# A change to a kernel

A Trainium2 kernel in raw Bass. Each change is traced through the code before it is run; then its result is given, and at the end why.

## The inputs

From the reference program:

~~~python
kernel_name = 'mk_adaln_d2_jaxref_r8_0a9a56'
~~~

The reference program's inputs, by name, type and shape:

~~~text
L0_attn_x: float32 [4, 512, 128]
L0_attn_Wqkv: float32 [384, 128]
L0_attn_Wout: float32 [128, 128]
L0_attn_bout: float32 [128]
L0_ffn_rms_w: float32 [128]
L0_ffn_gate_w: float32 [8, 128]
L0_ffn_W1: float32 [8, 128, 512]
L0_ffn_b1: float32 [8, 512]
L0_ffn_W2: float32 [8, 512, 128]
L0_ffn_b2: float32 [8, 128]
L0_c: float32 [4, 128]
L0_wmod: float32 [128, 768]
L1_attn_past_states: float32 [2, 1, 256, 128]
L1_attn_Wq: float32 [128, 128]
L1_attn_bq: float32 [128]
L1_attn_Wk: float32 [128, 128]
L1_attn_bk: float32 [128]
L1_attn_Wv: float32 [128, 128]
L1_attn_bv: float32 [128]
L1_attn_Wo: float32 [128, 128]
L1_attn_bo: float32 [128]
L1_attn_Wrq: float32 [128, 128]
L1_attn_brq: float32 [128]
L1_attn_Wrk: float32 [128, 128]
L1_attn_brk: float32 [128]
L1_attn_Wrv: float32 [128, 128]
L1_attn_brv: float32 [128]
L1_attn_Wg: float32 [256, 128]
L1_attn_bg: float32 [128]
L1_ffn_Wg: float32 [128, 8]
L1_ffn_W1: float32 [8, 128, 512]
L1_ffn_W3: float32 [8, 128, 512]
L1_ffn_W2: float32 [8, 512, 128]
L1_c: float32 [4, 128]
L1_wmod: float32 [128, 768]
~~~

## The kernel

This version passes the check below. Parts that the changes do not touch are left out, as marked.

~~~python
from contextlib import ExitStack
import concourse.bass as bass
from concourse import mybir
F32 = mybir.dt.float32
F32R = mybir.dt.float32r
BF16 = mybir.dt.bfloat16
I32 = mybir.dt.int32
U32 = mybir.dt.uint32
ALU = mybir.AluOpType
ACT = mybir.ActivationFunctionType
AX = mybir.AxisListType
NB, NT, D, H, DH = 4, 16, 128, 16, 8
F, E = 512, 8
SCALE = DH ** -0.5
HI = -4096
QKW = 1040
BR = {"qkv": (0, 384), "o0": (384, 128), "o1": (512, 128), "rq": (640, 128), "rkv": (768, 256), "g": (1024, 128)}
NBR = 1152
SLOTS = (NT + E - 1, 2 * NT + E - 1)
def call(method, *args, **kw):
    return method, args, kw
class Queues:
    ENGINES = ("pe", "dve", "act", "pool", "sp")
    def __init__(self, nc, ctx):
        self.nc, self.ctx = nc, ctx
        self.items = {e: [] for e in self.ENGINES}
        self.sems = {e: ctx.enter_context(nc.semaphore("s_" + e)) for e in self.ENGINES}
        self.count = {}
    def put(self, eng, fn, *waits, sig=True):
        if sig:
            self.count[eng] = self.count.get(eng, 0) + 1
        self.items[eng].append((flat(waits), fn, eng if sig else None, 1))
        return (eng, self.count.get(eng, 0))
    def dma(self, eng, sem, fn, *waits):
        if sem not in self.sems:
            self.sems[sem] = self.ctx.enter_context(self.nc.semaphore("d_" + sem))
        self.count[sem] = self.count.get(sem, 0) + 16
        self.items[eng].append((flat(waits), fn, sem, 16))
        return (sem, self.count[sem])
    def now(self, *engs):
        return [(e, self.count[e]) for e in engs if self.count.get(e)]
# ... lines 42 to 57 left out
def flat(waits):
    out = []
    for w in waits:
        if isinstance(w, list):
            out += flat(w)
        elif w is not None:
            out.append(w)
    return out
def drive(*gens):
    play({0: list(gens)}, [])
def play(starts, later):
    active, n = [], 0
    while active or later or any(k >= n for k in starts):
        active += starts.get(n, []) + later
        later.clear()
        for g in list(active):
            try:
                next(g)
            except StopIteration:
                active.remove(g)
        n += 1
def slow(g):
    for _ in g:
        yield
        yield
def program(nc, d):
    with ExitStack() as ctx:
        Q = Queues(nc, ctx)
        base = (nc.sbuf_base + 63) // 64 * 64
        top = [base]
        def at(name, shape, dt, off):
            return nc.alloc_sbuf_tensor_at(name, shape, dt, offset=off)
        def sb(name, shape, dt=F32):
            n = 4 if dt != BF16 else 2
            for s in shape[1:]:
                n *= s
            off = top[0]
            top[0] = (off + n + 63) // 64 * 64
            return at(name, shape, dt, off)
        def ps(name, n):
            return ctx.enter_context(nc.psum_tensor(name, [128, n], F32))
# ... lines 99 to 105 left out
        ones2 = sb("ones2", [2, 128], F32R)
# ... lines 107 to 130 left out
        W2 = sb("W2", [128, E, 4, D])
        wmod = [at(f"wmod{l}", [128, 768], F32, fw0 + 3072 * l) for l in range(2)]
        scb = at("scb", [128, 8, 128], F32, fw0 + 6144)
        maskf = at("maskf", [128, 128], F32, fw0 + 10240)
        brf = at("brf", [2, NBR], F32, fw0 + 10752)
        brh = at("brh", [2, NBR], F32, fw0 + 10752 + 4 * NBR)
        zero = at("zero", [128, 128], F32, fw0 + 10752 + 8 * NBR)
        RKbd = at("RKbd", [128, 4, 4, 512], F32R, fw0)
        att0 = top[0]
        QK = [sb(f"QK{i}", [128, 4, QKW]) for i in range(2)]
# ... lines 141 to 147 left out
        M = [sb(f"M{i}", [128, 4, 4, 2]) for i in range(2)]
        R = sb("R", [128, 4, 4])
# ... lines 150 to 156 left out
        RV = sb("RV", [128, 4, H, 32])
# ... lines 158 to 173 left out
        carry = sb("carry", [128, NT + 1, E])
        cmp = sb("cmp", [128, E, NT])
        tiles = sb("tiles", [128, E])
        cum = sb("cum", [128, E])
        basee = sb("basee", [128, E])
        pick = sb("pick", [128, NT, E])
        posf = sb("posf", [128, NT])
        pos = [sb(f"pos{i}", [128, NT], U32) for i in range(2)]
        ecmp = sb("ecmp", [1, SLOTS[1], E])
        eidf = sb("eidf", [1, SLOTS[1]])
        eid = sb("eid", [1, SLOTS[1]], I32)
        W3 = sb("W3", [128, E, F])
        Xs_off = top[0]
        Xs = sb("Xs", [128, SLOTS[1], D])
        XsT = [sb(f"XsT{i}", [128, 4, 128]) for i in range(3)]
        w1d = [sb(f"w1d{i}", [128, F]) for i in range(2)]
        w3d = [sb(f"w3d{i}", [128, F]) for i in range(2)]
        w2d = [sb(f"w2d{i}", [128, 4, D]) for i in range(2)]
        b1d = [sb(f"b1d{i}", [2, F], F32R) for i in range(2)]
        b2d = [sb(f"b2d{i}", [2, D], F32R) for i in range(2)]
        hbuf = [sb(f"hbuf{i}", [128, 4, 128]) for i in range(2)]
        gbuf = [sb(f"gbuf{i}", [128, 512]) for i in range(2)]
        Yt = [sb(f"Yt{i}", [128, D]) for i in range(4)]
        b1r = sb("b1r", [2, E, F], F32R)
        b2r = sb("b2r", [2, E, D], F32R)
        ffn_end = top[0]
        bf = at("bf", [2, E * F], F32, Xs_off)
        Xs2 = at("Xs2", [2, E * F], F32, Xs_off + 16384)
        G = [at(f"G{i}", [128, NT, D], F32, Xs_off + 8192 * i) for i in range(2)]
        assert ffn_end <= att_end
        Xd = [nc.dram_tensor(f"Xd{l}", (SLOTS[l] * 128, D), F32, kind="Internal").ap() for l in range(2)]
        Yd = [nc.dram_tensor(f"Yd{l}", (SLOTS[l] * 128, D), F32, kind="Internal").ap() for l in range(2)]
        ld = {}
        def load(key, out, src, *w):
            ld[key] = Q.dma("sp", "ld_" + key, call(nc.sync.dma_start, out, src), *w)
        load("c", cT[:, :], d["cT"])
        load("wm0", wmod[0][:, :], d["wmod0"])
        for b in range(NB):
            load(f"x{b}", x[:, 4 * b:4 * b + 4, :], d["x"][b].rearrange("(t p) n -> p t n", p=128))
        load("id", ident[:, :], d["ident"])
        load("mask", maskf[:, :], d["mask"])
        load("wqkv0", wqkv[0][:, :], d["wqkv0"])
        load("wo0", wo[0][:, :], d["wo0"])
# ... lines 217 to 225 left out
        load("wg", wg[:, :, :], d["wg"].rearrange("(c p) n -> p c n", p=128))
        t_ones = Q.put("pool", call(nc.gpsimd.memset, ones2[:, :].bitcast(F32), 1.0))
        t_zero = Q.put("pool", call(nc.gpsimd.memset, zero[:, :], 0.0))
        for l in range(2):
            ld["zero", l] = Q.dma("sp", f"zero{l}", call(
                nc.sync.dma_start, Xd[l].rearrange("(s p) n -> p s n", p=128),
                zero[:, :].unsqueeze(1).broadcast_to([128, SLOTS[l], D])), t_zero)
        def two_rows(out, src, tmp, *w):
            h = Q.put("dve", call(nc.vector.tensor_scalar, tmp.bitcast(I32), src.bitcast(I32), HI, None,
                                  ALU.bitwise_and), ld["cols2"], *w)
            lo = Q.put("dve", call(nc.vector.tensor_tensor, src, src, tmp, ALU.subtract), h)
            lo = Q.put("dve", call(nc.vector.tensor_scalar, src, src, cols2[:, 1:2], None, ALU.mult), lo)
            return Q.put("dve", call(nc.vector.scalar_tensor_tensor, out, tmp, cols2[:, 0:1], src, ALU.mult, ALU.add),
                         lo)
        t_brow = two_rows(brow[:, :], brf[:, :], brh[:, :], ld["brow"])
        t_z = {}
        for i in range(2):
# ... lines 243 to 250 left out
        t_onesm = Q.put("pool", call(nc.gpsimd.memset, onesm, 1.0))
        t_idb = Q.put("dve", call(nc.vector.tensor_copy, identb[:, :], ident[:, :]), ld["id"])
        t_mkb = Q.put("dve", call(nc.vector.tensor_copy, maskb[:, :], maskf[:, :]), ld["mask"])
        S = {"misc": [], "pv": [], "mx": [[], []], "st": [[], []], "E": [[] for _ in range(4)],
             "xh": [], "hT": [], "oT": [], "Ksb": [[], []], "Kbd": [[t_z["kbd", i]] for i in range(3)],
             "Qa": [[], []], "Qb": [[], []], "PVs": [[], []], "M": [[], []], "R": [],
             "QK": [[t_z["qk", i]] for i in range(2)], "V": [[t_z["v", i]] for i in range(2)],
             "Ot": [[] for _ in range(4)], "outs": [[], []], "outT": [[], []], "ei": 0, "mi": 0, "si": 0}
        def pe(fn, *w, sig=False):
            return Q.put("pe", fn, *w, sig=sig)
        def dve(fn, *w):
            return Q.put("dve", fn, *w)
        def act(fn, *w):
            return Q.put("act", fn, *w)
        def pool(fn, *w):
            return Q.put("pool", fn, *w)
        def transposes(src, n, *w):
            for t in range(n):
                tok = pe(call(nc.tensor.transpose, misc[:, t * 128:(t + 1) * 128], src(t), ident[:, :]),
                         S["misc"], ld["id"], *w, sig=(t == n - 1))
            return tok
# ... lines 272 to 309 left out
        def ln_stats(waits, eps):
            tok = []
            for t in range(NT):
                tok.append(dve(call(nc.vector.bn_stats, stats[:, t, :], x[:, t, :]), waits(t)))
            for t in range(NT):
                a = dve(call(nc.vector.bn_aggr, mv[:, t, :], stats[:, t, :]), tok[t], S.get("mv"))
            a = dve(call(nc.vector.tensor_scalar, rstd[:, :, :], mv[:, :, 1:2], eps, None, ALU.add), a)
            a = act(call(nc.scalar.activation, rstd[:, :, :], rstd[:, :, :], ACT.Sqrt), a)
            return dve(call(nc.vector.reciprocal, rstd[:, :, :], rstd[:, :, :]), a)
        def split_q(buf, src, n, waits):
            q = QK[buf]
            def v(o):
                return q[:, 0:n, 0:512].rearrange("p t (h r) -> p t h r", r=32)[:, :, :, o:o + 8]
# ... lines 323 to 353 left out
                def qk(o, t=t):
                    return q[:, t, :].rearrange("p (two n) -> p two n", two=2)[:, :, 0:512] \
                        .rearrange("p two (h r) -> p two h r", r=32)[:, :, :, o:o + 8]
# ... lines 357 to 390 left out
        def qprep(u):
            kind, k, b, g = units[u]
            i, q = u % 2, QK[k % 2]
            tok = transposes(lambda t: q[:, t, g * 128:(g + 1) * 128], 4, S["rdy", k])
            S["qa", u] = act(call(nc.scalar.activation, Qa[i][:, :], misc[:, :], ACT.Copy), tok, S["Qa"][i])
            S["misc"] = [S["qa", u]]
            yield
# ... lines 398 to 433 left out
                def col(c, mc=mc, p=p):
                    return mc[:, :, :, 24 + 2 * p + c]
# ... lines 436 to 469 left out
            def finish(p, tok):
                a = act(call(nc.scalar.activation, PVs[p][:, :], pv[:, :], ACT.Copy), tok, S["PVs"][p])
                S["pv"] = [a]
                later.append(finish2(p, a, p == 1 and rec))
# ... lines 474 to 533 left out
        def all_of(k):
            return [S["o", k, g] for g in range(4)]
        def residual(l, b, src, w, which):
            gm = modB[l][b][:, which * 128:(which + 1) * 128].unsqueeze(1).broadcast_to([128, 4, 128])
            tmp = oT[:, :].rearrange("p (t n) -> p t n", t=4)
            a = dve(call(nc.vector.tensor_tensor, tmp, src.rearrange("p (t n) -> p t n", t=4), gm, ALU.mult),
                    w, t_modB[l][b])
            xx = x[:, 4 * b:4 * b + 4, :]
            return a, dve(call(nc.vector.tensor_tensor, xx, xx, tmp, ALU.add), a)
        def project(lhs, wt, bias, waits):
            for t in range(4):
                sl = slice(t * 128, (t + 1) * 128)
                pe(call(nc.tensor.matmul, misc[:, sl], ones2[:, :], brs[bias], start=True, stop=False),
                   S["misc"], t_ones, t_brow)
                for n, (lt, w) in enumerate(zip(lhs, wt)):
                    tok = pe(call(nc.tensor.matmul, misc[:, sl], lt[:, sl], w, start=False,
                                                                        stop=(n == len(lhs) - 1)),
                             waits, sig=(t == 3 and n == len(lhs) - 1))
            return tok
        def epi0(b, k):
            o = Ot[k % 4]
            tok = transposes(lambda t: o[:, t, :], 4, all_of(k))
            S["Ot"][k % 4] = [tok]
            a = act(call(nc.scalar.activation, oT[:, :], misc[:, :], ACT.Copy), tok, S["oT"])
            S["misc"] = [a]
            yield
            tok = project([oT], [wo[0][:, :]], "o0", [a, ld["wo0"]])
            a, z = residual(0, b, misc[:, :], [tok], 0)
            S["misc"] = [a]
            S["oT"] = [z]
            S["x", b] = z
        def epi_self(b, k, k2):
            o, p = Ot[k % 4], b % 2
            tok = transposes(lambda t: o[:, t, :], 4, all_of(k))
            S["Ot"][k % 4] = [tok]
            a = act(call(nc.scalar.activation, oT[:, :], misc[:, :], ACT.Copy), tok, S["oT"])
            S["misc"] = [a]
            yield
            tok = project([oT], [wo[1][:, :]], "o1", [a, ld["wo1"]])
            S["oT"] = [tok]
            a = act(call(nc.scalar.activation, outs[p][:, :], misc[:, :], ACT.Copy), tok, S["outs"][p])
            S["misc"] = [a]
            yield
            tok = transposes(lambda t: outs[p][:, t * 128:(t + 1) * 128], 4, a)
            a2 = act(call(nc.scalar.activation, outT[p][:, :], misc[:, :], ACT.Copy), tok, S["outT"][p])
            S["misc"] = [a2]
            S["out", b] = [a, a2]
            yield
            tok = project([outT[p]], [wrq[:, :]], "rq", [a2, ld["wrq"]])
            a, r = split_q(k2 % 2, misc[:, :], 4, [tok] + S["QK"][k2 % 2])
            S["misc"] = [a]
            S["QK"][k2 % 2] = list(r)
            S["rdy", k2] = r
        def epi_rec(b, k):
            o, p = Ot[k % 4], b % 2
            tok = transposes(lambda t: o[:, t, :], 4, all_of(k))
            a = act(call(nc.scalar.activation, oT[:, :], misc[:, :], ACT.Copy, scale=0.5), tok, S["oT"])
            S["misc"] = [a]
            yield
            tok = project([outT[p], oT], [wg[:, 0, :], wg[:, 1, :]], "g", [a, S["out", b], ld["wg"]])
            S["outT"][p] = [tok]
            a = act(call(nc.scalar.activation, oT[:, :], misc[:, :], ACT.Tanh, scale=0.5), tok)
            S["misc"] = [a]
            yield
            a = dve(call(nc.vector.tensor_scalar, oT[:, :], oT[:, :], 0.5, 0.5, ALU.mult, ALU.add), a)
            of = o[:, :, :].rearrange("p t n -> p (t n)")
            m = dve(call(nc.vector.scalar_tensor_tensor, of, of, 0.5, outs[p][:, :], ALU.mult, ALU.subtract),
                    all_of(k), S["out", b], tok)
            a = pool(call(nc.gpsimd.tensor_tensor, oT[:, :], oT[:, :], of, ALU.mult), a, m)
            S["Ot"][k % 4] = [a]
            a = pool(call(nc.gpsimd.tensor_tensor, oT[:, :], oT[:, :], outs[p][:, :], ALU.add), a)
            S["outs"][p] = [a]
            yield
# ... lines 607 to 610 left out
        def pipeline(prep):
            starts = {}
            for u in range(len(units)):
                for step, g in ((16 * u + 2, kprep(u)), (16 * u + 6, qprep(u)), (16 * u + 10, front(u)),
                                (16 * u + 32, back(u))):
                    starts.setdefault(step, []).append(g)
            for step, g in prep:
                starts.setdefault(step, []).append(slow(g))
            play(starts, later)
        lnt = ln_stats(lambda t: ld[f"x{t // 4}"], 1e-5)
        units[:] = [("L0", b, b, g) for b in range(NB) for g in range(4)]
        drive(prep_qkv(0, 0, 0, lnt))
        pipeline([(64 * b - 24, prep_qkv(0, b, b, lnt)) for b in range(1, NB)]
                 + [(64 * b + 106, epi0(b, b)) for b in range(NB)])
        def ffn(l):
            every = Q.now("pe", "dve", "act", "pool", "sp")
            ns = SLOTS[l]
            xw = [S["x", b] for b in range(NB)]
            if l == 0:
                t1 = Q.dma("sp", "bf", call(nc.sync.dma_start, bf[:, :], d["b1"]), every)
                t1 = two_rows(b1r[:, :, :].rearrange("p e f -> p (e f)"), bf[:, :], Xs2[:, :], t1)
                t2 = Q.dma("sp", "bf", call(nc.sync.dma_start, bf[:, 0:E * D], d["b2"]), t1)
                t_b = two_rows(b2r[:, :, :].rearrange("p e f -> p (e f)"), bf[:, 0:E * D], Xs2[:, 0:E * D], t2)
                wld = [ld["w1"], ld["w2"], t_b]
            else:
                wld = []
                for key, out, src in (("l1w1", W1[:, :, :], d["L1W1"].rearrange("e p f -> p e f")),
                                      ("l1w3", W3[:, :, :], d["L1W3"].rearrange("e p f -> p e f")),
                                      ("l1w2", W2[:, :, :, :].rearrange("p e c n -> p (e c) n"),
                                       d["L1W2"].rearrange("e (c p) n -> p (e c) n", p=128))):
                    wld.append(Q.dma("sp", "ld_" + key, call(nc.sync.dma_start, out, src), every))
            lnt = ln_stats(lambda t: xw, 1e-5)
            for n in range(NT):
                a = dve(call(nc.vector.tensor_scalar, fh[:, n, :], x[:, n, :], mv[:, n, 0:1], rstd[:, n, :],
                             ALU.subtract, ALU.mult), lnt, every)
            S["mv"] = [a]
            for b in range(NB):
                f4 = fh[:, 4 * b:4 * b + 4, :]
                cb = modB[l][b][:, 384:512].unsqueeze(1).broadcast_to([128, 4, 128])
                sbm = modB[l][b][:, 256:384].unsqueeze(1).broadcast_to([128, 4, 128])
                m = dve(call(nc.vector.tensor_tensor, f4, f4, cb, ALU.mult), a, t_modB[l][b])
                m = dve(call(nc.vector.tensor_tensor, f4, f4, sbm, ALU.add), m)
            a = m
            if l == 0:
                f = None
                for n in range(NT):
                    f = act(call(nc.scalar.activation, fsq[:, :], fh[:, n, :], ACT.Square, accum_out=ms[:, n:n + 1]),
                            a, every, f)
                f = dve(call(nc.vector.tensor_scalar, ms[:, :], ms[:, :], 1.0 / D, 1e-6, ALU.mult, ALU.add), f)
                f = act(call(nc.scalar.activation, ms[:, :], ms[:, :], ACT.Sqrt), f)
                f = dve(call(nc.vector.reciprocal, ms[:, :], ms[:, :]), f)
                for n in range(NT):
                    a = dve(call(nc.vector.tensor_scalar, fh[:, n, :], fh[:, n, :], ms[:, n:n + 1], None, ALU.mult), f)
            for b in range(NB):
                tok = transposes(lambda t, b=b: fh[:, 4 * b + t, :], 4, a)
                dst = xnT[:, b * 512:(b + 1) * 512]
                if l == 0:
                    z = dve(call(nc.vector.tensor_scalar, dst, misc[:, :], rmsw[:, 0:1], None, ALU.mult), tok,
                            ld["rms"])
                else:
                    z = act(call(nc.scalar.activation, dst, misc[:, :], ACT.Copy), tok, every)
                S["misc"] = [z]
            for n in range(NT):
                tok = pe(call(nc.tensor.matmul, misc[:, n * 8:n * 8 + 8], xnT[:, n * 128:(n + 1) * 128],
                              gate_w[l][:, :], start=True, stop=True), z, S["misc"], ld[f"gw{l}"], sig=(n == NT - 1))
            a = dve(call(nc.vector.tensor_copy, lg[:, :, :], misc[:, 0:128].rearrange("p (n e) -> p n e", e=8)), tok)
            S["misc"] = [a]
# ... lines 678 to 683 left out
            def col(t, i):
                return t[:, :, i:i + 1].broadcast_to([128, NT, E])
            top_k = l + 1
            for i in range(top_k):
                c = dve(call(nc.vector.tensor_tensor, hot[i][:, :, :], io, col(ixf, i), ALU.is_equal), g, ld["iotas"])
            if l == 0:
                members = hot[0]
            else:
                members = both
                c = dve(call(nc.vector.tensor_tensor, both[:, :, :], hot[0][:, :, :], hot[1][:, :, :], ALU.add), c)
            flat2 = members[:, :, :].rearrange("p n e -> p (n e)")
            pe(call(nc.tensor.matmul, misc[:, 0:128], tri[:, :], flat2, start=True, stop=True), c, S["misc"], ld["tri"])
            tok = pe(call(nc.tensor.matmul, misc[:, 128:256], onesm, flat2, start=True, stop=True), t_onesm, sig=True)
            a = dve(call(nc.vector.tensor_copy, rank[:, :, :], misc[:, 0:128].rearrange("p (n e) -> p n e", e=E)), tok)
            a = dve(call(nc.vector.tensor_copy, tot[:, :, :], misc[:, 128:256].rearrange("p (n e) -> p n e", e=E)), tok)
            S["misc"] = [a]
            z = dve(call(nc.vector.memset, carry[:, 0, :], 0.0))
            for n in range(NT):
                z = dve(call(nc.vector.tensor_tensor, carry[:, n + 1, :], carry[:, n, :], tot[:, n, :], ALU.add), z, a)
            cnt = carry[:, NT, :].unsqueeze(2).broadcast_to([128, E, NT])
            steps = iotas[:, 8:8 + NT].unsqueeze(1).broadcast_to([128, E, NT])
            z = dve(call(nc.vector.tensor_tensor, cmp[:, :, :], cnt, steps, ALU.is_gt), z)
            z = dve(call(nc.vector.tensor_reduce, tiles[:, :], cmp[:, :, :], AX.X, ALU.add), z)
            z = dve(call(nc.vector.tensor_copy, cum[:, 0:1], tiles[:, 0:1]), z)
            for i in range(1, E):
                z = dve(call(nc.vector.tensor_tensor, cum[:, i:i + 1], cum[:, i - 1:i], tiles[:, i:i + 1], ALU.add), z)
            ecum = z
            z = dve(call(nc.vector.tensor_tensor, basee[:, :], cum[:, :], tiles[:, :], ALU.subtract), z)
            z = dve(call(nc.vector.tensor_scalar, basee[:, :], basee[:, :], 128.0, None, ALU.mult), z)
            z = dve(call(nc.vector.tensor_tensor, rank[:, :, :], rank[:, :, :], carry[:, 0:NT, :], ALU.add), z)
            z = dve(call(nc.vector.tensor_tensor, rank[:, :, :], rank[:, :, :],
                         basee[:, :].unsqueeze(1).broadcast_to([128, NT, E]), ALU.add), z)
            t_pos = []
            for i in range(top_k):
                z = dve(call(nc.vector.tensor_tensor, pick[:, :, :], rank[:, :, :], hot[i][:, :, :], ALU.mult), z)
                z = dve(call(nc.vector.tensor_reduce, posf[:, :], pick[:, :, :], AX.X, ALU.add), z)
                z = dve(call(nc.vector.tensor_copy, pos[i][:, :], posf[:, :]), z)
                t_pos.append(z)
            scat = []
            for n in range(NT):
                for i in range(top_k):
                    scat.append(Q.dma("pool", f"scat{l}", call(
                        nc.gpsimd.indirect_dma_start, Xd[l], bass.IndirectOffsetOnAxis(pos[i][:, n:n + 1], 0),
                        fh[:, n, :], None), t_pos[i], ld["zero", l]))
            xl = []
            half = (ns + 1) // 2
            for h0, h1 in ((0, half), (half, ns)):
                xl.append(Q.dma("sp", f"xs{l}{h0}", call(
                    nc.sync.dma_start, Xs[:, h0:h1, :],
                    Xd[l].rearrange("(s p) n -> p s n", p=128)[:, h0:h1, :]), scat[-1], wld[-1] if l == 0 else None,
                    every))
            ej = iotas[0:1, 24:24 + ns].unsqueeze(2).broadcast_to([1, ns, E])
            cu = cum[0:1, :].unsqueeze(1).broadcast_to([1, ns, E])
            z = dve(call(nc.vector.tensor_tensor, ecmp[:, 0:ns, :], ej, cu, ALU.is_ge), ecum)
            z = dve(call(nc.vector.tensor_reduce, eidf[:, 0:ns], ecmp[:, 0:ns, :], AX.X, ALU.add), z)
            z = dve(call(nc.vector.tensor_scalar, eidf[:, 0:ns], eidf[:, 0:ns], float(E - 1), None, ALU.min), z)
            t_eid = dve(call(nc.vector.tensor_copy, eid[:, 0:ns], eidf[:, 0:ns]), z)
            if l == 0:
                h = dve(call(nc.vector.tensor_tensor, ex[:, :, :], lg[:, :, :], col(mx8, 0), ALU.subtract))
                h = act(call(nc.scalar.activation, ex[:, :, :], ex[:, :, :], ACT.Exp), h)
                h = dve(call(nc.vector.tensor_reduce, wts[0][:, :], ex[:, :, :], AX.X, ALU.add), h)
                t_w = dve(call(nc.vector.reciprocal, wts[0][:, :], wts[0][:, :]), h)
            else:
                h = dve(call(nc.vector.tensor_tensor, wts[1][:, :], mx8[:, :, 1], mx8[:, :, 0], ALU.subtract))
                h = act(call(nc.scalar.activation, wts[1][:, :], wts[1][:, :], ACT.Exp), h)
                h = dve(call(nc.vector.tensor_scalar, wts[0][:, :], wts[1][:, :], 1.0, None, ALU.add), h)
                h = dve(call(nc.vector.reciprocal, wts[0][:, :], wts[0][:, :]), h)
                t_w = dve(call(nc.vector.tensor_tensor, wts[1][:, :], wts[1][:, :], wts[0][:, :], ALU.mult), h)
            def expert_copies(j):
                i = j % 2
                v = nc.vector.value_load(eid[0:1, j:j + 1], min_val=0, max_val=E - 1)
                e1 = bass.ds(v, 1)
                nc.vector.tensor_copy(w1d[i][:, :], W1[:, e1, :].rearrange("p o f -> p (o f)"))
                if l == 0:
                    nc.vector.tensor_copy(b1d[i][:, :], b1r[:, e1, :].rearrange("p o f -> p (o f)"))
                    nc.vector.tensor_copy(b2d[i][:, :], b2r[:, e1, :].rearrange("p o f -> p (o f)"))
                else:
                    nc.vector.tensor_copy(w3d[i][:, :], W3[:, e1, :].rearrange("p o f -> p (o f)"))
                return nc.vector.tensor_copy(w2d[i][:, :, :].rearrange("p c n -> p (c n)"),
                                             W2[:, e1, :, :].rearrange("p o c n -> p (o c n)"))
            hb = [st[0][:, 0:512], st[0][:, 512:1024], st[1][:, 0:512], st[1][:, 512:1024]]
            hfree = [S["st"][0], S["st"][0], S["st"][1], S["st"][1]]
            yfree = [S["mx"][0], S["mx"][1]]
            wfree, xfree = [[], []], [[], [], []]
            hbfree, gfree, ytfree = [[], []], [[], []], [[] for _ in range(4)]
            t_wd, t_x, t_h, ydma = {}, {}, {}, []
            def get_weights(j):
                t_wd[j] = dve(call(expert_copies, j), t_eid, wld, wfree[j % 2], every)
            def get_x(q):
                m = min(4, ns - 4 * q)
                tok = transposes(lambda t: Xs[:, 4 * q + t, :], m, xl)
                dst = XsT[q % 3][:, 0:m, :].rearrange("p s n -> p (s n)")
                if l == 0:
                    a = dve(call(nc.vector.tensor_scalar, dst, misc[:, 0:128 * m], rmsw[:, 0:1], None, ALU.mult),
                            tok, xfree[q % 3], every)
                else:
                    a = dve(call(nc.vector.tensor_copy, dst, misc[:, 0:128 * m]), tok, xfree[q % 3], every)
                S["misc"] = [a]
                t_x[q] = a
            def hidden(j):
                i = j % 2
                xt = XsT[(j // 4) % 3][:, j % 4, :]
                bk = (2 * i, 2 * i + 1) if l else (j % 4,)
                ws = [t_wd[j], t_x[j // 4]]
                for s_, w in zip(bk, (w1d[i], w3d[i])):
                    for f in range(4):
                        fs = slice(f * 128, (f + 1) * 128)
                        if l == 0:
                            pe(call(nc.tensor.matmul, hb[s_][:, fs], b1d[i][:, fs], ones2[:, :], start=True,
                                    stop=False), ws, hfree[s_], t_ones)
                        tok = pe(call(nc.tensor.matmul, hb[s_][:, fs], w[:, fs], xt, start=(l == 1), stop=True),
                                 ws, hfree[s_], sig=(f == 3))
                ho = hbuf[i][:, :, :].rearrange("p f n -> p (f n)")
                if l == 0:
                    a = act(call(nc.scalar.activation, ho, hb[bk[0]], ACT.Silu), tok, hbfree[i], every)
                    hfree[bk[0]] = [a]
                else:
                    a = act(call(nc.scalar.activation, gbuf[i][:, :], hb[bk[0]], ACT.Silu), tok, gfree[i], every)
                    hfree[bk[0]] = [a]
                    a = dve(call(nc.vector.tensor_tensor, ho, hb[bk[1]], gbuf[i][:, :], ALU.mult), a, hbfree[i])
                    hfree[bk[1]] = [a]
                    gfree[i] = [a]
                t_h[j] = a
                if j % 4 == 3:
                    xfree[(j // 4) % 3] = [tok]
            def output(j):
                i = j % 2
                y = mx[i][:, 0:128]
                if l == 0:
                    pe(call(nc.tensor.matmul, y, ones2[:, :], b2d[i][:, :], start=True, stop=False), t_wd[j], yfree[i])
                for f in range(4):
                    tok = pe(call(nc.tensor.matmul, y, hbuf[i][:, f, :], w2d[i][:, f, :], start=(l == 1 and f == 0),
                                  stop=(f == 3)), t_h[j], yfree[i], sig=(f == 3))
                hbfree[i] = [tok]
                wfree[i] = [tok]
                a = act(call(nc.scalar.activation, Yt[j % 4][:, :], y, ACT.Copy), tok, ytfree[j % 4], every)
                yfree[i] = [a]
                t = Q.dma("sp", f"y{l}{j % 4}", call(nc.sync.dma_start, Yd[l][j * 128:(j + 1) * 128, :],
                                                     Yt[j % 4][:, :]), a)
                ytfree[j % 4] = [t]
                ydma.append(t)
            get_weights(0)
            get_x(0)
            get_weights(1)
            get_x(1)
            for j in range(ns):
                hidden(j)
                if j:
                    output(j - 1)
                    if j + 1 < ns:
                        get_weights(j + 1)
                if j % 4 == 2 and 4 * (j // 4 + 2) < ns:
                    get_x(j // 4 + 2)
            output(ns - 1)
            S["st"] = [hfree[0] + hfree[1], hfree[2] + hfree[3]]
            S["mx"] = yfree
            for b in range(NB):
                gt = []
                for n in range(4 * b, 4 * b + 4):
                    for i in range(top_k):
                        gt.append(Q.dma("pool", f"gath{l}{b}", call(
                            nc.gpsimd.indirect_dma_start, G[i][:, n, :], None, Yd[l],
                            bass.IndirectOffsetOnAxis(pos[i][:, n:n + 1], 0)), ydma[-4:], t_x[(ns - 1) // 4]))
                gs = [G[i][:, 4 * b:4 * b + 4, :] for i in range(top_k)]
                for i in range(top_k):
                    wb = wts[i][:, 4 * b:4 * b + 4].unsqueeze(2).broadcast_to([128, 4, D])
                    a = dve(call(nc.vector.tensor_tensor, gs[i], gs[i], wb, ALU.mult), gt[-1], t_w)
                if top_k == 2:
                    a = dve(call(nc.vector.tensor_tensor, gs[0], gs[0], gs[1], ALU.add), a)
                gm = modB[l][b][:, 128:256].unsqueeze(1).broadcast_to([128, 4, 128])
                xx = x[:, 4 * b:4 * b + 4, :]
                a = dve(call(nc.vector.tensor_tensor, gs[0], gs[0], gm, ALU.mult), a)
                S["x", b] = dve(call(nc.vector.tensor_tensor, xx, xx, gs[0], ALU.add), a)
        ffn(0)
        every = Q.now("pe", "dve", "act", "pool", "sp")
        for i in range(2):
            a = pool(call(nc.gpsimd.memset, QK[i][:, :, :], 0.0), every)
            S["QK"][i] = [pool(call(nc.gpsimd.memset,
                QK[i][:, :, 512:1024].rearrange("p t (h r) -> p t h r", r=32)[:, :, :, 24:26], -1.0), a)]
            a = pool(call(nc.gpsimd.memset, Va[i][:, :, :, :], 0.0), every)
            S["V"][i] = [pool(call(nc.gpsimd.memset, Va[i][:, :, :, 8:9], 1.0), a)]
        for i in range(3):
            S["Kbd"][i] = [pool(call(nc.gpsimd.memset, Kbd[i][:, :, :].bitcast(F32), 0.0), every)]
        a = pool(call(nc.gpsimd.memset, RV[:, :, :, :], 0.0), every)
        t_rv = pool(call(nc.gpsimd.memset, RV[:, :, :, 8:9], 1.0), a)
        t_rk0 = pool(call(nc.gpsimd.memset, RKbd[:, :, :, :].bitcast(F32), 0.0), every)
        for key in ("xh", "hT", "oT", "R"):
            S[key] = list(every)
        for key in ("Ksb", "Qa", "Qb", "PVs", "M", "outs", "outT"):
            S[key] = [list(every), list(every)]
        S["E"] = [list(every) for _ in range(4)]
        S["Ot"] = [list(every) for _ in range(4)]
        for k in [k for k in S if isinstance(k, tuple) and k[0] in ("rdy", "kbd", "qb", "o")]:
            del S[k]
        tp = Q.dma("sp", "past", call(nc.sync.dma_start,
            xh[:, :].rearrange("p (s n) -> p s n", s=4),
            d["past"].rearrange("q o (c p) n -> p (q o c) n", p=128)), every)
        tok = transposes(lambda t: xh[:, t * 128:(t + 1) * 128], 4, tp)
        S["xh"] = [tok]
        a = act(call(nc.scalar.activation, hT[:, :], misc[:, :], ACT.Copy), tok, S["hT"])
        S["misc"] = [a]
        kq = QK[1]
        k4 = kq[:, :, 512:1024].rearrange("p t (h r) -> p t h r", r=32)
        for t in range(4):
            pe(call(nc.tensor.matmul, misc[:, 0:256], ones2[:, :], brs["rkv"], start=True, stop=False),
               S["misc"], t_ones, t_brow)
            tok = pe(call(nc.tensor.matmul, misc[:, 0:256], hT[:, t * 128:(t + 1) * 128], wrkv[:, :], start=False,
                                             stop=True), a, ld["wrkv"], sig=True)
            s = misc[:, 0:128].rearrange("p (h r) -> p h r", r=8)
            h = dve(call(nc.vector.tensor_scalar, k4[:, t, :, 8:16].bitcast(I32), s.bitcast(I32), HI, None,
# ... lines 894 to 903 left out
        for g in range(4):
# ... lines 905 to 908 left out
            for j in range(4):
                r = slice(32 * j, 32 * j + 32)
                t = Q.dma("sp", f"rkbd{i}", call(nc.sync.dma_start,
                    RKbd[r, g, j, :].bitcast(F32), Ksb[i][r, :].bitcast(F32)),
                          a, t_rk0)
# ... lines 914 to 924 left out
        for k, (kind, b) in enumerate(seq):
            if k:
                prep.append((64 * k - 20, epi_self(b, where["self", b], k)) if kind == "rec" else
                            (64 * k - 24, prep_qkv(1, b, k, lnt)))
            if kind == "rec":
# ... lines 930 to 932 left out
        tok = None
        for b in range(NB):
            tok = Q.dma("sp", "out", call(nc.sync.dma_start,
                d["out"][b].rearrange("(t p) n -> p t n", p=128), x[:, 4 * b:4 * b + 4, :]), S["x", b])
        Q.items["sp"].append(([tok], None, None, 0))
        block = ctx.enter_context(nc.Block())
        @block.sync
        def _(e):
            Q.emit("sp", e)
        @block.gpsimd
        def _(e):
            Q.emit("pool", e)
        @block.scalar
        def _(e):
            Q.emit("act", e)
        @block.tensor
        def _(e):
            Q.emit("pe", e)
        @block.vector
        def _(e):
            Q.emit("dve", e)
def kernel(**inputs):
    import numpy as np
    import concourse.bacc as bacc
    from concourse.bass_utils import run_bass_kernel_spmd as run
    a = {k: np.ascontiguousarray(v) for k, v in inputs.items()}
    def order(w):
        return np.ascontiguousarray(np.concatenate([w[:, 128 * i:128 * i + 128] for i in (0, 1, 2, 5, 3, 4)], axis=1))
    q = np.arange(128)
    arrays = {
        "x": a["L0_attn_x"],
        "cT": np.concatenate([a["L0_c"].T, a["L1_c"].T], axis=1),
        "wmod0": order(a["L0_wmod"]),
        "wmod1": order(a["L1_wmod"]),
        "ident": np.eye(128, dtype=np.float32),
        "mask": np.where(q[None, :] > q[:, None], -1e30, 0.0).astype(np.float32),
        "tri": np.triu(np.ones((128, 128), np.float32), 1),
        "iotas": np.tile(np.concatenate([np.arange(8), 128 * np.arange(16), np.arange(40)]).astype(np.float32), (128, 1)),
        "cols2": np.eye(2, dtype=np.float32),
        "brow": np.tile(np.concatenate([a["L1_attn_bq"], a["L1_attn_bk"], a["L1_attn_bv"], a["L0_attn_bout"],
                                        a["L1_attn_bo"], a["L1_attn_brq"], a["L1_attn_brk"], a["L1_attn_brv"],
                                        a["L1_attn_bg"]]), (2, 1)),
        "b1": np.tile(a["L0_ffn_b1"].reshape(1, -1), (2, 1)),
        "b2": np.tile(a["L0_ffn_b2"].reshape(1, -1), (2, 1)),
        "wqkv0": a["L0_attn_Wqkv"].T,
        "wo0": a["L0_attn_Wout"].T,
        "gatew0": a["L0_ffn_gate_w"].T,
        "rmsw": a["L0_ffn_rms_w"][:, None],
        "L0W1": a["L0_ffn_W1"],
        "L0W2": a["L0_ffn_W2"],
        "past": a["L1_attn_past_states"],
        "wqkv1": np.concatenate([a["L1_attn_Wq"], a["L1_attn_Wk"], a["L1_attn_Wv"]], axis=1),
        "wo1": a["L1_attn_Wo"],
        "wrq": a["L1_attn_Wrq"],
        "wrkv": np.concatenate([a["L1_attn_Wrk"], a["L1_attn_Wrv"]], axis=1),
        "wg": a["L1_attn_Wg"],
        "gatew1": a["L1_ffn_Wg"],
        "L1W1": a["L1_ffn_W1"],
        "L1W3": a["L1_ffn_W3"],
        "L1W2": a["L1_ffn_W2"],
    }
    nc = bacc.Bacc("TRN2", target_bir_lowering=False, num_devices=1)
    host, aps = {}, {}
    for name, v in arrays.items():
        host["in_" + name] = np.ascontiguousarray(v)
        aps[name] = nc.dram_tensor("in_" + name, v.shape, mybir.dt.from_np(v.dtype), kind="ExternalInput").ap()
    aps["out"] = nc.dram_tensor("out_0", (4, 512, 128), mybir.dt.float32, kind="ExternalOutput").ap()
# ... lines 1000 to 1003 left out
~~~

## The check

Each version is built for the chip and then run in the instruction-level simulator with its race detector on. The run must end, and the outputs must be finite and agree with the reference within bounds. A version can fail by a data race, a semaphore race, a deadlock, NaN or inf, wrong values, a read of memory that it has not written, or a refusal by the build. The simulator fills memory that was never written with NaN and refuses most reads of bytes that still belong to an earlier tile.

## Change 1, to the kernel above

~~~diff
--- before.py
+++ after.py
@@ -16,6 +16,7 @@
 QKW = 1040
 BR = {"qkv": (0, 384), "o0": (384, 128), "o1": (512, 128), "rq": (640, 128), "rkv": (768, 256), "g": (1024, 128)}
 NBR = 1152
+NW = 4
 SLOTS = (NT + E - 1, 2 * NT + E - 1)
 def call(method, *args, **kw):
     return method, args, kw
@@ -186,19 +187,17 @@
         Xs_off = top[0]
         Xs = sb("Xs", [128, SLOTS[1], D])
         XsT = [sb(f"XsT{i}", [128, 4, 128]) for i in range(3)]
-        w1d = [sb(f"w1d{i}", [128, F]) for i in range(2)]
-        w3d = [sb(f"w3d{i}", [128, F]) for i in range(2)]
-        w2d = [sb(f"w2d{i}", [128, 4, D]) for i in range(2)]
-        b1d = [sb(f"b1d{i}", [2, F], F32R) for i in range(2)]
-        b2d = [sb(f"b2d{i}", [2, D], F32R) for i in range(2)]
-        hbuf = [sb(f"hbuf{i}", [128, 4, 128]) for i in range(2)]
+        w1d = [sb(f"w1d{i}", [128, F]) for i in range(NW)]
+        w3d = [sb(f"w3d{i}", [128, F]) for i in range(NW)]
+        w2d = [sb(f"w2d{i}", [128, 4, D]) for i in range(NW)]
+        b1d = [sb(f"b1d{i}", [128, 4]) for i in range(NW)]
+        b2d = [sb(f"b2d{i}", [128, D]) for i in range(NW)]
+        hbuf = [sb(f"hbuf{i}", [128, 4, 128]) for i in range(3)]
         gbuf = [sb(f"gbuf{i}", [128, 512]) for i in range(2)]
         Yt = [sb(f"Yt{i}", [128, D]) for i in range(4)]
-        b1r = sb("b1r", [2, E, F], F32R)
-        b2r = sb("b2r", [2, E, D], F32R)
+        b1s = sb("b1s", [128, E, 4])
+        b2s = sb("b2s", [128, E, D])
         ffn_end = top[0]
-        bf = at("bf", [2, E * F], F32, Xs_off)
-        Xs2 = at("Xs2", [2, E * F], F32, Xs_off + 16384)
         G = [at(f"G{i}", [128, NT, D], F32, Xs_off + 8192 * i) for i in range(2)]
         assert ffn_end <= att_end
         Xd = [nc.dram_tensor(f"Xd{l}", (SLOTS[l] * 128, D), F32, kind="Internal").ap() for l in range(2)]
@@ -627,11 +626,11 @@
             ns = SLOTS[l]
             xw = [S["x", b] for b in range(NB)]
             if l == 0:
-                t1 = Q.dma("sp", "bf", call(nc.sync.dma_start, bf[:, :], d["b1"]), every)
-                t1 = two_rows(b1r[:, :, :].rearrange("p e f -> p (e f)"), bf[:, :], Xs2[:, :], t1)
-                t2 = Q.dma("sp", "bf", call(nc.sync.dma_start, bf[:, 0:E * D], d["b2"]), t1)
-                t_b = two_rows(b2r[:, :, :].rearrange("p e f -> p (e f)"), bf[:, 0:E * D], Xs2[:, 0:E * D], t2)
-                wld = [ld["w1"], ld["w2"], t_b]
+                wld = [ld["w1"], ld["w2"],
+                       Q.dma("sp", "b1", call(nc.sync.dma_start, b1s[:, :, :].rearrange("p e c -> p (e c)"), d["b1"]),
+                             every),
+                       Q.dma("sp", "b2", call(nc.sync.dma_start, b2s[:, :, :].rearrange("p e n -> p (e n)"), d["b2"]),
+                             every)]
             else:
                 wld = []
                 for key, out, src in (("l1w1", W1[:, :, :], d["L1W1"].rearrange("e p f -> p e f")),
@@ -730,7 +729,7 @@
             for h0, h1 in ((0, half), (half, ns)):
                 xl.append(Q.dma("sp", f"xs{l}{h0}", call(
                     nc.sync.dma_start, Xs[:, h0:h1, :],
-                    Xd[l].rearrange("(s p) n -> p s n", p=128)[:, h0:h1, :]), scat[-1], wld[-1] if l == 0 else None,
+                    Xd[l].rearrange("(s p) n -> p s n", p=128)[:, h0:h1, :]), scat[-1],
                     every))
             ej = iotas[0:1, 24:24 + ns].unsqueeze(2).broadcast_to([1, ns, E])
             cu = cum[0:1, :].unsqueeze(1).broadcast_to([1, ns, E])
@@ -750,13 +749,13 @@
                 h = dve(call(nc.vector.reciprocal, wts[0][:, :], wts[0][:, :]), h)
                 t_w = dve(call(nc.vector.tensor_tensor, wts[1][:, :], wts[1][:, :], wts[0][:, :], ALU.mult), h)
             def expert_copies(j):
-                i = j % 2
+                i = j % NW
                 v = nc.vector.value_load(eid[0:1, j:j + 1], min_val=0, max_val=E - 1)
                 e1 = bass.ds(v, 1)
                 nc.vector.tensor_copy(w1d[i][:, :], W1[:, e1, :].rearrange("p o f -> p (o f)"))
                 if l == 0:
-                    nc.vector.tensor_copy(b1d[i][:, :], b1r[:, e1, :].rearrange("p o f -> p (o f)"))
-                    nc.vector.tensor_copy(b2d[i][:, :], b2r[:, e1, :].rearrange("p o f -> p (o f)"))
+                    nc.vector.tensor_copy(b1d[i][:, :], b1s[:, e1, :].rearrange("p o f -> p (o f)"))
+                    nc.vector.tensor_copy(b2d[i][:, :], b2s[:, e1, :].rearrange("p o f -> p (o f)"))
                 else:
                     nc.vector.tensor_copy(w3d[i][:, :], W3[:, e1, :].rearrange("p o f -> p (o f)"))
                 return nc.vector.tensor_copy(w2d[i][:, :, :].rearrange("p c n -> p (c n)"),
@@ -764,11 +763,11 @@
             hb = [st[0][:, 0:512], st[0][:, 512:1024], st[1][:, 0:512], st[1][:, 512:1024]]
             hfree = [S["st"][0], S["st"][0], S["st"][1], S["st"][1]]
             yfree = [S["mx"][0], S["mx"][1]]
-            wfree, xfree = [[], []], [[], [], []]
-            hbfree, gfree, ytfree = [[], []], [[], []], [[] for _ in range(4)]
+            wfree, xfree = [[] for _ in range(NW)], [[], [], []]
+            hbfree, gfree, ytfree = [[], [], []], [[], []], [[] for _ in range(4)]
             t_wd, t_x, t_h, ydma = {}, {}, {}, []
             def get_weights(j):
-                t_wd[j] = dve(call(expert_copies, j), t_eid, wld, wfree[j % 2], every)
+                t_wd[j] = dve(call(expert_copies, j), t_eid, wld, wfree[j % NW], every)
             def get_x(q):
                 m = min(4, ns - 4 * q)
                 tok = transposes(lambda t: Xs[:, 4 * q + t, :], m, xl)
@@ -785,22 +784,22 @@
                 xt = XsT[(j // 4) % 3][:, j % 4, :]
                 bk = (2 * i, 2 * i + 1) if l else (j % 4,)
                 ws = [t_wd[j], t_x[j // 4]]
-                for s_, w in zip(bk, (w1d[i], w3d[i])):
+                for s_, w in zip(bk, (w1d[j % NW], w3d[j % NW])):
                     for f in range(4):
                         fs = slice(f * 128, (f + 1) * 128)
-                        if l == 0:
-                            pe(call(nc.tensor.matmul, hb[s_][:, fs], b1d[i][:, fs], ones2[:, :], start=True,
-                                    stop=False), ws, hfree[s_], t_ones)
-                        tok = pe(call(nc.tensor.matmul, hb[s_][:, fs], w[:, fs], xt, start=(l == 1), stop=True),
+                        tok = pe(call(nc.tensor.matmul, hb[s_][:, fs], w[:, fs], xt, start=True, stop=True),
                                  ws, hfree[s_], sig=(f == 3))
-                ho = hbuf[i][:, :, :].rearrange("p f n -> p (f n)")
+                ho = hbuf[j % 3]
                 if l == 0:
-                    a = act(call(nc.scalar.activation, ho, hb[bk[0]], ACT.Silu), tok, hbfree[i], every)
+                    for f in range(4):
+                        a = act(call(nc.scalar.activation, ho[:, f, :], hb[bk[0]][:, f * 128:(f + 1) * 128], ACT.Silu,
+                                     bias=b1d[j % NW][:, f:f + 1]), tok, hbfree[j % 3], every)
                     hfree[bk[0]] = [a]
                 else:
                     a = act(call(nc.scalar.activation, gbuf[i][:, :], hb[bk[0]], ACT.Silu), tok, gfree[i], every)
                     hfree[bk[0]] = [a]
-                    a = dve(call(nc.vector.tensor_tensor, ho, hb[bk[1]], gbuf[i][:, :], ALU.mult), a, hbfree[i])
+                    a = dve(call(nc.vector.tensor_tensor, ho[:, :, :].rearrange("p f n -> p (f n)"), hb[bk[1]],
+                                 gbuf[i][:, :], ALU.mult), a, hbfree[j % 3])
                     hfree[bk[1]] = [a]
                     gfree[i] = [a]
                 t_h[j] = a
@@ -809,32 +808,36 @@
             def output(j):
                 i = j % 2
                 y = mx[i][:, 0:128]
+                for f in range(4):
+                    tok = pe(call(nc.tensor.matmul, y, hbuf[j % 3][:, f, :], w2d[j % NW][:, f, :], start=(f == 0),
+                                  stop=(f == 3)), t_h[j], yfree[i], sig=(f == 3))
+                hbfree[j % 3] = [tok]
                 if l == 0:
-                    pe(call(nc.tensor.matmul, y, ones2[:, :], b2d[i][:, :], start=True, stop=False), t_wd[j], yfree[i])
-                for f in range(4):
-                    tok = pe(call(nc.tensor.matmul, y, hbuf[i][:, f, :], w2d[i][:, f, :], start=(l == 1 and f == 0),
-                                  stop=(f == 3)), t_h[j], yfree[i], sig=(f == 3))
-                hbfree[i] = [tok]
-                wfree[i] = [tok]
-                a = act(call(nc.scalar.activation, Yt[j % 4][:, :], y, ACT.Copy), tok, ytfree[j % 4], every)
+                    a = dve(call(nc.vector.tensor_tensor, Yt[j % 4][:, :], y, b2d[j % NW][:, :], ALU.add), tok,
+                            ytfree[j % 4], every)
+                    wfree[j % NW] = [a]
+                else:
+                    a = act(call(nc.scalar.activation, Yt[j % 4][:, :], y, ACT.Copy), tok, ytfree[j % 4], every)
+                    wfree[j % NW] = [tok]
                 yfree[i] = [a]
                 t = Q.dma("sp", f"y{l}{j % 4}", call(nc.sync.dma_start, Yd[l][j * 128:(j + 1) * 128, :],
                                                      Yt[j % 4][:, :]), a)
                 ytfree[j % 4] = [t]
                 ydma.append(t)
-            get_weights(0)
-            get_x(0)
-            get_weights(1)
-            get_x(1)
-            for j in range(ns):
-                hidden(j)
-                if j:
-                    output(j - 1)
-                    if j + 1 < ns:
-                        get_weights(j + 1)
+            for q in range(2):
+                get_x(q)
+            for j in range(2):
+                get_weights(j)
+            lag = 2
+            for j in range(ns + lag):
+                if j < ns:
+                    hidden(j)
                 if j % 4 == 2 and 4 * (j // 4 + 2) < ns:
                     get_x(j // 4 + 2)
-            output(ns - 1)
+                if j >= lag:
+                    output(j - lag)
+                if j + 2 < ns:
+                    get_weights(j + 2)
             S["st"] = [hfree[0] + hfree[1], hfree[2] + hfree[3]]
             S["mx"] = yfree
             for b in range(NB):
@@ -972,8 +975,8 @@
         "brow": np.tile(np.concatenate([a["L1_attn_bq"], a["L1_attn_bk"], a["L1_attn_bv"], a["L0_attn_bout"],
                                         a["L1_attn_bo"], a["L1_attn_brq"], a["L1_attn_brk"], a["L1_attn_brv"],
                                         a["L1_attn_bg"]]), (2, 1)),
-        "b1": np.tile(a["L0_ffn_b1"].reshape(1, -1), (2, 1)),
-        "b2": np.tile(a["L0_ffn_b2"].reshape(1, -1), (2, 1)),
+        "b1": a["L0_ffn_b1"].reshape(8, 4, 128).transpose(2, 0, 1).reshape(128, 32),
+        "b2": np.tile(a["L0_ffn_b2"].reshape(1, -1), (128, 1)),
         "wqkv0": a["L0_attn_Wqkv"].T,
         "wo0": a["L0_attn_Wout"].T,
         "gatew0": a["L0_ffn_gate_w"].T,
~~~

### Trace

1. The diff, hunk by hunk.
 - `NW = 4`: a new module constant.
 - Allocations: `w1d`, `w3d`, `w2d` go from 2 to 4 slots. `b1d` becomes [128, 4] F32 x4, `b2d` [128, D] F32 x4, `hbuf` 3 slots. `b1r`, `b2r` become `b1s`, `b2s`, and `bf`, `Xs2` go.
 - Bias load: two DMAs on new semaphores `b1`, `b2`; the `two_rows` calls go.
 - Xs load: the wait `wld[-1] if l == 0 else None` goes.
 - `expert_copies`, `get_weights`, `wfree`: index mod NW.
 - `hidden`: bias matmuls go; layer 0 has four Silu with `bias=`; `hbuf` index is j % 3.
 - `output`: the bias matmul goes; layer 0 evacuates by a DVE add.
 - Loop: lag 2, weights requested at j+2.
 - Host: layouts of `b1`, `b2`.

2. Does the space still satisfy `assert ffn_end <= att_end`? Per partition, with 64-byte rounding: w1d, w3d, w2d each gain 2 x 2048, so +12288. b1d goes from 4096 to 4 x 64 = 256, so -3840. b2d goes from 1024 to 2048, so +1024. hbuf gains 2048. b1r (16384) becomes b1s (128), so -16256. b2r and b2s are both 4096. The sum is -4736, so `ffn_end` moves down. `G` needs 16384 bytes from `Xs_off`, and `Xs` holds 39 x 512 = 19968, so `G` still lies inside `Xs`.

3. Do the bias bytes arrive in the right layout? Host b1 is `reshape(8, 4, 128).transpose(2, 0, 1).reshape(128, 32)`, so element [p, 4e+f] is b1[e, 128f+p]. The destination `b1s` flattened is [128, 32]. b2 tiled is [128, 1024], matching `b2s` flattened. The matmul `hb[s_][:, fs]` = w[:, fs].T @ xt puts hidden unit 128f+p on partition p and tokens on columns, so `b1d[j % NW][:, f:f + 1]` is the right per-partition column. In `output`, y has tokens on partitions and D on columns, so b2 replicated over partitions is right.

4. Who writes `b1s` and `b2s` before the first read? Each DMA has its own semaphore, target 16, and both tokens are in `wld`. `get_weights` passes `wld` to the DVE call, so the copies follow both landings. The DMAs wait on `every`, so attention's engine accesses to the overlaid bytes are finished.

5. What did the removed wait on the Xs load protect? `wld[-1]` was `t_b`, the last DVE step reading `bf` and `Xs2`, both laid over Xs. Those tensors are gone and `b1s`, `b2s` have addresses of their own after `Yt`. The load keeps `scat[-1]` and `every`. Nothing in the printed layer 0 code writes Xs between them.

6. Are the new operands legal? The Silu has PSUM input, SBUF output and a [128, 1] fp32 SBUF bias; the Trainium skill's page "ScalarE: Activation LUTs" gives bias as an immediate or a per-partition pointer operand, added before the function. The DVE add takes one PSUM tensor (`y`) and one SBUF tensor (`b2d`); two PSUM tensors would be the forbidden case. All start at partition 0, so no quadrant mismatch arises.

7. Does accumulation in PSUM survive? In `hidden` each 128-column piece is one matmul with `start=True, stop=True`. Four pieces share bank `hb[j % 4]`; a later start clears the bank's written-bits but not data, as the Trainium skill's PSUM page says, and no piece accumulates afterwards. In `output`, `start=(f == 0)` opens the group in both layers and f = 1..3 add; no other start falls in that bank between them in PE order, the next output using the other `mx`. If the two `mx` shared a bank, the groups would still be sequential on PE.

8. Could ACT read a bank still being written? The token is the f == 3 matmul, and matmuls complete in order. All four Silu wait for it. `hfree[bk[0]] = [a]` is the last Silu, and ACT is strict FIFO. hidden(4) on bank 0 waits for hidden(0)'s last Silu.

9. Is `b1d` ready when ACT reads it? The Silu waits only `tok`, `hbfree` and `every`. The matmul behind `tok` waited on `ws`, which holds `t_wd[j]`, the count of the last copy (`w2d`) in `expert_copies`. The b1d copy precedes that on the FIFO DVE queue. The chain DVE to PE to ACT is complete.

10. Is `b2d` ready for the DVE add, a same-engine read after write? The add waits on PE `tok`, whose matmuls wait on `t_h[j]`, which follows `t_wd[j]`. The wait is therefore through semaphores, not queue order. `w2d` reads on PE, no longer behind an explicit `t_wd[j]`, are covered the same way.

11. Weight slots by hand. Prologue: weights 0, 1. j=0: hidden(0), weights 2. j=1: hidden(1), weights 3. j=2: hidden(2), get_x(2), output(0), then weights 4 in slot 0, whose `wfree[0]` was just set by output(0). j=10: hidden(10), get_x(4), output(8), weights 12 in slot 0, freed by output(8). j=22, the last of layer 0: hidden(22), output(20), no weights. j=23, 24: outputs 21, 22. Layer 1 ends at j=40 with output(38). In layer 0 `wfree` is the DVE add, which follows output's PE, hence the last Silu reading b1d and the w1d matmuls. In layer 1 `tok` of output covers w1d, w3d, w2d, all PE reads.

12. `hbuf` with lag 2: hidden(3) writes slot 0; output(0) ran at j=2 and set `hbfree[0]`. hidden(4) takes slot 1, read by output(1) at j=3. The three slots suffice.

13. `XsT`: get_x(3) at j=6 writes slot 0; `xfree[0]` was set by hidden(3). For ns=23 the last call is q=5 at j=14, m=3; for ns=39 it is q=9 at j=30, m=3. In the tail j >= ns the condition is false.

14. Can the new order deadlock? Every wait is on a token already returned by an earlier `put` or `dma`, so a dependency never points forward in construction order, and each queue follows that order. PE waits for weights 2 at hidden(2), queued at j=0. No cycle forms. `emit` is not printed.

15. `Yt`: the layer 0 writer is now DVE, waiting on `ytfree[j % 4]`, and the DMA waits on that add. `ydma[-4:]` are outputs 19 to 22, one per semaphore, so the cumulative targets cover all stores before the gathers. `yfree[i]` is the DVE token, which output(j+2)'s matmuls wait on. Layer 1's ACT write waits `every`, and layer 0's store was awaited through the gathers DVE consumed.

16. No fault was found. The riskiest new access is ACT's read of `b1d` and its refill two trips later; `ws = [t_wd[j], t_x[j // 4]]` closes the first side and `wfree[j % NW] = [a]` the second. The remaining doubt lies in omitted lines such as `emit`. The forecast is a pass.

Verdict before the run: it passes the check (chance of passing: 93 in 100).

### Result

The version passed the check.

## Why change 1 passed

A near version failed with a data race:

~~~text
RaceCondition: Single-core race (core 0)
WRITE(w1d0_163) without proper synchronization with prior op READ(w1d0_163) which is PE instruction #1679, but this WRITE is only synchronized with PE instructions through #1678.
Prior Instruction I-4847 :  PE Matmult wait:S[s_dve]>=667 out=[dt.float32@st0_set:[[1024, 128], [1, 128]]] in=[dt.float32@XsT0_160_set:[[512, 128], [1, 128]], dt.float32@w1d0_163_set:[[512, 128], [1, 128]]] start_tensor_calc=True stop_tensor_calc=True tile_size=(128, 128) tile_position=(0, 0) 
Current Instruction I-10367 : DVE TensorCopy out=[dt.float32@w1d0_163_set:[[512, 128], [1, 512]]] in=[dt.float32@W1_85_set:R[DVE_tmp_10372][[4096, 128], [1, 512]]] 
~~~

From that version to this one:

~~~diff
--- before.py
+++ after.py
@@ -831,6 +831,4 @@
             lag = 2
             for j in range(ns + lag):
-                if j + 2 < ns:
-                    get_weights(j + 2)
                 if j < ns:
                     hidden(j)
@@ -839,4 +837,6 @@
                 if j >= lag:
                     output(j - lag)
+                if j + 2 < ns:
+                    get_weights(j + 2)
             S["st"] = [hfree[0] + hfree[1], hfree[2] + hfree[3]]
             S["mx"] = yfree
~~~

The easiest place to break is the refill of a weight slot. `get_weights(j)` waits on `wfree[j % NW]` as that list stands when the call is built, and only `output` fills it. With `NW = 4` and `lag = 2`, `get_weights(j + 2)` reuses the slot of chunk j-2, whose last reader is `output(j - lag)` in the same trip. In this version the line `get_weights(j + 2)` stands after `output(j - lag)`. At j=2, weights 4 for slot 0 therefore wait on the token from output(0), which follows the reads of `w1d0` and `w2d0`.

The near version differs only in that line's place, at the top of the trip. At j=2 `wfree[0]` is still `[]`, so the copy carries no wait on slot 0's readers. The message names the DVE TensorCopy into `w1d0_163` (I-10367) and a PE Matmult reading it (I-4847), with PE covered only through #1678. The operands `XsT0`, `w1d0` and `st0` fit hidden(0), likely in layer 0, and #1678 is likely the last transpose of `get_x(1)`. The code and the message decide the rule: a refill's wait must cover all the slot's readers, here through the last reader's token, so that reader must be queued first.

On a chip. No chip run of this version is shown, and a pass in the simulator leaves that open.

The trace in hindsight. Step 11 decided it: it ran j=2, 10 and 22 and found the refills at j=2 and j=10 after the `output` that freed the slot, and none at j=22, citing `wfree[0]` "was just set by output(0)". The near version's message confirms that order is what protects `w1d0`. The result settles, for the simulator, the doubt about the left-out `emit` in step 14; step 7's "If the two `mx` shared a bank" stays unseen, because that allocation is not printed.

To carry over. When a software-pipelined loop refills a rotating slot using a wait list read at the moment of the call, check on the first reuse trip that the slot's last reader has already been queued and has stored its token.
